# A change to a kernel

A Trainium2 kernel in raw Bass. Each change is traced through the code before it is run; then its result is given, and at the end why.

## The inputs

From the reference program:

~~~python
kernel_name = 'mk_adj_seq_d2_adj_r2_1f9991'
~~~

The reference program's inputs, by name, type and shape:

~~~text
x: float32 [16, 512, 256]
adj: int32 [16, 512, 512]
L0_gnn_Wq: float32 [2, 128, 256]
L0_gnn_bq: float32 [2, 128]
L0_gnn_Wk: float32 [2, 128, 256]
L0_gnn_bk: float32 [2, 128]
L0_gnn_Wc: float32 [2, 256, 256]
L0_gnn_ln_g: float32 [2, 256]
L0_gnn_ln_b: float32 [2, 256]
L1_gnn_Wq: float32 [256, 256]
L1_gnn_bq: float32 [256]
L1_gnn_Wk: float32 [256, 256]
L1_gnn_bk: float32 [256]
L1_gnn_Wv: float32 [256, 256]
L1_gnn_bv: float32 [256]
L1_gnn_Wo: float32 [256, 256]
L1_gnn_bo: float32 [256]
L1_gnn_gamma: float32 [256]
L1_gnn_beta: float32 [256]
~~~

## The kernel

This version passes the check below. Parts that the changes do not touch are left out, as marked.

~~~python
from contextlib import ExitStack
import concourse.bass as bass
from concourse import mybir
P = 128
NB, N, D = 16, 512, 256
F = 128
H, HD = 8, 32
NT = N // P
DC = D // P
LN_EPS = 1e-5
L0_SCALE = float(F) ** -0.5
L1_SCALE = float(HD) ** -0.5
MASKED = -1e30
ALL_MASKED = 1e28
BIG = 3e38
LOOP_SLOTS = [("H", 2, "i"), ("L", 1, "i+1"), ("H", 3, "i"), ("H", 4, "i"), ("H", 5, "i"), ("L", 0, "i+2"),
              ("H", 6, "i"), ("H", 7, "i"), ("H", 0, "i+1"), ("H", 1, "i+1")]
LOOPS = NB - 2
TAIL_SLOTS = ([("H", 2, "i"), ("L", 1, "i+1")] + [("H", h, "i") for h in range(3, 8)]
              + [("H", h, "i+1") for h in range(8)])
AHEAD = 3
LOOP_JOBS = [
    ("V", 1, "i", 0, (0, 1)), ("X", 0, "i+2", 0, (2, 2)), ("QK", 1, "i+2", 0, (4, 5)),
    ("AV", 0, "i+1", 1, (6, 7, 8, 9)), ("R", None, "i", 0, (11,)), ("OG", 1, "i", 0, (11, 13, 14)),
    ("N", None, "i+1", 1, (11,)), ("X2", 0, "i+1", 0, (14, 14)),
    ("XW", 0, "i+2", 0, (16, 17)), ("QH", 0, "i+1", 0, (19, 20)),
    ("AV", 1, "i+2", 0, (22, 23, 24, 25)), ("N", None, "i+2", 0, (27,)), ("QH", 0, "i+1", 1, (27, 28)),
    ("R", None, "i", 1, (31,)), ("OG", 0, "i", 1, (31, 33, 34)),
    ("X", 1, "i+2", 1, (30, 30)), ("QK", 1, "i+2", 1, (32, 33)), ("XW", 1, "i+2", 1, (35, 36)),
    ("WO", 0, "i", 0, (37, 38)),
]
PRO_BLOCKS = [
    ([("L", 0, 0)], [("X", 0, 0, 0), ("QK", 1, 0, 0)],
     [("XW", 0, 0, 0, (0, 0)), ("W", 1, 0, 0, (1,)), ("AV", 0, 0, 0, (2, 3, 3, 3)), ("N", None, 0, 0, (3,))]),
    ([("L", 1, 0)], [("X", 1, 0, 1), ("QK", 0, 0, 1)],
     [("XW", 1, 0, 1, (0, 0)), ("X", 0, 1, 0, (1, 1)), ("QK", 1, 1, 0, (2, 2)),
      ("AV", 0, 0, 1, (2, 3, 3, 3)), ("XW", 1, 1, 0, (3, 3)), ("N", None, 0, 1, (3,))]),
    ([("L", 0, 1)], [],
     [("X2", 0, 0, 0, (0, 0)), ("QH", 1, 0, 0, (1, 1)), ("QH", 0, 0, 1, (2, 2)),
      ("AV", 1, 1, 0, (2, 3, 3, 3)), ("N", None, 1, 0, (3,))]),
    ([("H", 0, 0), ("H", 1, 0)], [],
     [("X", 0, 1, 1, (0, 0)), ("QK", 0, 1, 1, (2, 3)), ("XW", 1, 1, 1, (4, 5))]),
]
TAIL_JOBS = [
    ("V", 1, "i", 0, (0, 1)),
    ("AV", 0, "i+1", 1, (6, 7, 8, 9)), ("R", None, "i", 0, (11,)), ("OG", 1, "i", 0, (11, 13, 14)),
    ("N", None, "i+1", 1, (11,)), ("X2", 0, "i+1", 0, (13, 13)),
    ("QH", 0, "i+1", 0, (15, 16)), ("QH", 0, "i+1", 1, (18, 19)),
    ("R", None, "i", 1, (27,)), ("OG", 1, "i", 1, (27, 29, 30)),
    ("V", 0, "i+1", 0, (31, 32)), ("WO", 1, "i", 0, (33, 34)),
    ("R", None, "i+1", 0, (43,)), ("OG", 0, "i+1", 0, (43, 45, 46)),
    ("R", None, "i+1", 1, (58,)), ("OG", 0, "i+1", 1, (59, 59, 59)), ("WO", 1, "i+1", 0, (59, 59)),
]
PARTS = {"AV": 4, "OG": 3, "R": 1, "N": 1, "W": 1}
DVE_TILES, LAST_DVE_TILES = (3,), (1, 3)
def graph_attention(nc, x, adj, l0, l1, out):
    fp32, fp16, bf16, i32 = mybir.dt.float32, mybir.dt.float16, mybir.dt.bfloat16, mybir.dt.int32
    fp32r = mybir.dt.float32r
    ALU, ACT = mybir.AluOpType, mybir.ActivationFunctionType
    x_v = x.rearrange("b (t p) d -> b p t d", p=P)
    adj_v = adj.rearrange("b (t p) k -> b p t k", p=P)
    out_v = out.rearrange("b (t p) d -> b p t d", p=P)
    ctx = ExitStack()
    with ctx:
        def sb(name, shape, dt=fp32):
            return ctx.enter_context(nc.sbuf_tensor(name, shape, dt))
        def sem(name):
            return ctx.enter_context(nc.semaphore(name))
# ... lines 69 to 71 left out
        wq1 = sb("wq1", [P, 2, DC, D], fp32r)
        wk1 = sb("wk1", [P, 2, DC, D], fp32r)
        wv1 = sb("wv1", [P, 2, DC, D], fp32r)
        wo1 = sb("wo1", [P, DC, D])
        bq0 = sb("bq0", [P, 2])
        bk0 = sb("bk0", [P, 2])
        bq1 = sb("bq1", [P, DC])
        bk1 = sb("bk1", [P, DC])
        gain_c = sb("gain_c", [P, 2, DC])
        shift_c = sb("shift_c", [P, 2, DC])
        bx1 = sb("bx1", [P, D])
        bv1 = sb("bv1", [P, D])
        bo1 = sb("bo1", [P, D])
        gain = sb("gain", [P, 3, D])
        shift = sb("shift", [P, 3, D])
# ... lines 87 to 109 left out
        y_f = sb("y_f", [P, NT, D])
# ... lines 111 to 123 left out
        minus_mean = {s: sb(f"minus_mean_{s}", [P, NT]) for s in "LF"}
        var_eps = {s: sb(f"var_eps_{s}", [P, NT]) for s in "LF"}
        rstd = {s: sb(f"rstd_{s}", [P, NT]) for s in "LF"}
        raw_flat = pt_h[:].rearrange("p h t n -> p (h t n)")
        raw, at = {}, 0
# ... lines 129 to 132 left out
        ps_s = [ctx.enter_context(nc.psum_tensor(f"ps_s{n}", [P, N], fp32)) for n in range(2)]
        ps_t = [ctx.enter_context(nc.psum_tensor(f"ps_t{n}", [P, NT, P], fp32)) for n in range(2)]
        ps_j = [[ctx.enter_context(nc.psum_tensor(f"ps_j{a}{h}", [P, N], fp32)) for h in range(2)]
                for a in range(2)]
        bounce = nc.dram_tensor("bounce", [DC, 4, HD, 4, N], fp16).ap()
        weights_in = sem("weights_in")
        ident_zero, ident_in, half_in = sem("ident_zero"), sem("ident_in"), sem("half_in")
        x_in, adj_in = sem("x_in"), sem("adj_in")
        mask0_ready, mask1_ready = sem("mask0_ready"), sem("mask1_ready")
        maskh_ready = [sem(f"maskh{r}_ready") for r in range(NT)]
        scores_done, masked, exps = sem("scores_done"), sem("masked"), sem("exps")
        transposed, copied_act, copied_dve = sem("transposed"), sem("copied_act"), sem("copied_dve")
        done = {j: sem(f"{j}_done") for j in
                ("X", "QK", "AV", "XW", "X2", "Q", "K", "V", "O", "RB", "WO")}
        xt_hi, qk_hi, xt2_hi = sem("xt_hi"), sem("qk_hi"), sem("xt2_hi")
        xt_ready, qk_ready, xw_ready = sem("xt_ready"), sem("qk_ready"), sem("xw_ready")
        xt2_ready, v_ready = sem("xt2_ready"), sem("v_ready")
        weights0_in, wide_ready = sem("weights0_in"), sem("wide_ready")
        bias_sums, bias_ready = sem("bias_sums"), sem("bias_ready")
        scaled, weights_hi, weights_ready = sem("scaled"), sem("weights_hi"), sem("weights_ready")
        hi_ready = {j: sem(f"{j}_hi_ready") for j in "QK"}
        lo_ready = {j: sem(f"{j}_lo_ready") for j in "QK"}
        bounced = [sem(f"bounced{c}") for c in range(DC)]
        stacked = [sem(f"stacked{c}") for c in range(DC)]
        rinv_ready, r_l_ready = sem("rinv_ready"), sem("r_l_ready")
        sum_f_ready, r_h_ready, r_wide_ready = sem("sum_f_ready"), sem("r_h_ready"), sem("r_wide_ready")
        rb_ready, ot_ready = sem("rb_ready"), sem("ot_ready")
        y_ready = {s: sem(f"y_ready_{s}") for s in "LF"}
        stats_ready = {s: sem(f"stats_ready_{s}") for s in "LF"}
        aggregated = {s: sem(f"aggregated_{s}") for s in "LF"}
        moments_ready = {s: sem(f"moments_ready_{s}") for s in "LF"}
        rstd_ready = {s: sem(f"rstd_ready_{s}") for s in "LF"}
        normed = {s: sem(f"normed_{s}") for s in "LF"}
        gained = {s: sem(f"gained_{s}") for s in "LF"}
        ln_done = {s: sem(f"ln_done_{s}") for s in "LF"}
        xres_ready, out_stored = sem("xres_ready"), sem("out_stored")
        waits_passed = sem("waits_passed")
        FIRST = 2
        N_WEIGHTS0_IN = 3 + 2
        N_WEIGHTS_IN = 4 + 4 + 2 + 2 * 3
        def slots_before(i):
            return sum(len(slots) for slots, _, _ in PRO_BLOCKS) + len(LOOP_SLOTS) * i
        LAST_SLOTS = slots_before(LOOPS) + len(TAIL_SLOTS) - H
        def by_dve(q, r):
            return r in (LAST_DVE_TILES if isinstance(q, int) and q >= LAST_SLOTS else DVE_TILES)
        def copied(q, r):
            mine = [t for t in range(NT) if by_dve(q, t) == by_dve(q, r)]
            before = q * (len(DVE_TILES) if by_dve(q, r) else NT - len(DVE_TILES))
            if isinstance(q, int) and q >= LAST_SLOTS:
                more = (q - LAST_SLOTS) * (len(LAST_DVE_TILES) - len(DVE_TILES))
                before += more if by_dve(q, r) else -more
            return copied_dve if by_dve(q, r) else copied_act, before + mine.index(r) + 1
        def early(count, n):
            return isinstance(count, int) and count < n
        def settle(eng):
            eng.sem_inc(waits_passed, 1)
        def program(walk, loop):
            q, last = 0, []
            for n, (slots, pre, jobs) in enumerate(PRO_BLOCKS):
                after = ("H", 2, 0) if n == len(PRO_BLOCKS) - 1 else None
                walk(block(q, slots, pre=pre, jobs=jobs, last=last, after=after))
                q += len(slots)
                last += [row[:4] for row in (*pre, *jobs)]
            def named(rows, i):
                graph_of = {"i": i, "i+1": i + 1, "i+2": i + 2}
                return [tuple(graph_of.get(v, v) if isinstance(v, str) else v for v in row) for row in rows]
            def before_loop_body(i):
                return [("WO", 0, i - 1, 0), ("XW", 1, i + 1, 1)]
            with loop(0, LOOPS) as i:
                walk(block(slots_before(i), named(LOOP_SLOTS, i), jobs=named(LOOP_JOBS, i),
                           last=before_loop_body(i), before=True, after=("H", 2, i + 1)))
            i = LOOPS
            walk(block(slots_before(i), named(TAIL_SLOTS, i), jobs=named(TAIL_JOBS, i),
                       last=before_loop_body(i), before=True))
        class block:
            def __init__(self, q0, slots, pre=(), jobs=(), last=(), before=False, after=None):
                self.q0, self.slots, self.before, self.after = q0, slots, before, after
                self.n = len(slots) * NT
# ... lines 211 to 220 left out
            def tile(self, k):
                s, r = k // NT, k % NT
                if s < len(self.slots):
                    return (self.q0 + s, r, *self.slots[s])
                return None if self.after is None else (self.q0 + s, r, *self.after)
            def tiles_at(self, k, ahead):
                first = not self.before and k == 0
                ks = range(0 if first else k + ahead, k + ahead + 1)
                return [t for t in map(self.tile, ks) if t is not None]
            def slot_of(self, kind, n, b):
                for s, (kind_, n_, b_) in enumerate(self.slots):
                    same_graph = b is b_ or (isinstance(b, int) and isinstance(b_, int) and b == b_)
                    if (kind_, n_) == (kind, n) and same_graph:
                        return self.q0 + s
                return self.q0 - 1
            def late_jobs(self, k):
                got = list(self.jobs.get(k - 1, ()))
                return got + (list(self.jobs.get(k, ())) if k >= self.n - 1 else [])
        PART_PAIRS = ((0, 0), (0, 1), (1, 0))
        split_weights = [
            [(raw["wq0"][:, l * DC * F:(l + 1) * DC * F], lambda a, l=l: wq0[:, a, l].rearrange("p c f -> p (c f)")),
             (raw["wk0"][:, l * DC * F:(l + 1) * DC * F], lambda a, l=l: wk0[:, a, l].rearrange("p c f -> p (c f)")),
             (raw["wc0"][:, l * DC * D:(l + 1) * DC * D], lambda a, l=l: wc0[:, a, l].rearrange("p c f -> p (c f)"))]
            for l in range(2)]
        split_weights[1] += [
            (raw["wq1"], lambda a: wq1[:, a].rearrange("p c f -> p (c f)")),
            (raw["wk1"], lambda a: wk1[:, a].rearrange("p c f -> p (c f)")),
            (raw["wv1"], lambda a: wv1[:, a].rearrange("p c f -> p (c f)")),
        ]
        blk = ctx.enter_context(nc.Block())
        @blk.sync
        def _(sp):
            sp.dma_start(x0[:], x_v[0]).then_inc(x_in, 16)
            for name, src in (("wq0", l0["Wq"]), ("wk0", l0["Wk"]), ("wc0", l0["Wc"])):
                sp.dma_start(raw[name].rearrange("p (l c f) -> p l c f", l=2, c=DC),
                             src.rearrange("l (c p) f -> p l c f", p=P)).then_inc(weights0_in, 16)
            for dst, src in ((bq0, l0["bq"]), (bk0, l0["bk"])):
                sp.dma_start(dst[:], src).then_inc(weights0_in, 16)
            sp.dma_start(adj_t[:], adj_v[0]).then_inc(adj_in, 16)
            for dst, src in ((raw["wq1"], l1["Wq"]), (raw["wk1"], l1["Wk"]), (raw["wv1"], l1["Wv"]),
                             (wo1[:].rearrange("p c e -> p (c e)"), l1["Wo"])):
                sp.dma_start(dst.rearrange("p (c e) -> p c e", c=DC),
                             src.rearrange("(c p) e -> p c e", p=P)).then_inc(weights_in, 16)
            for dst, src in ((bq1[:], l1["bq"]), (bk1[:], l1["bk"]),
                             (gain_c[:].rearrange("p l c -> p (l c)"), l0["g_c"]),
                             (shift_c[:].rearrange("p l c -> p (l c)"), l0["b_c"])):
                sp.dma_start(dst, src).then_inc(weights_in, 16)
            for dst, src in ((bv1, l1["bv"]), (bo1, l1["bo"])):
                sp.dma_start(dst[:], src.partition_broadcast(P)).then_inc(weights_in, 16)
            for n, (g, s) in enumerate(((l0["g"][0], l0["b"][0]), (l0["g"][1], l0["b"][1]), (l1["g"], l1["b"]))):
                sp.dma_start(gain[:, n], g.partition_broadcast(P)).then_inc(weights_in, 16)
                sp.dma_start(shift[:, n], s.partition_broadcast(P)).then_inc(weights_in, 16)
            def load_adj(b):
                sp.wait_ge(mask0_ready, b)
                settle(sp)
                sp.dma_start(adj_t[:], adj_v[b]).then_inc(adj_in, 16)
            def load_x(b):
                sp.wait_ge(y_ready["L"], 2 * (2 * (b - 1) + 1))
                settle(sp)
                sp.dma_start(x0[:], x_v[b]).then_inc(x_in, 16)
            def copy_mask1(b):
                if not early(b, 1):
                    for r in range(NT):
                        sp.wait_ge(maskh_ready[r], 16 * b)
                        settle(sp)
                sp.wait_ge(mask0_ready, b + 1)
                settle(sp)
                sp.dma_start(mask_a1[:], mask_a0[:]).then_inc(mask1_ready, 16)
            def copy_maskh(b, tiles, each):
                for r in range(NT):
                    sp.wait_ge(masked, tiles + each * (r + 1))
                    settle(sp)
                    sp.wait_ge(mask1_ready, 16 * (b + 1))
                    settle(sp)
                    sp.dma_start(mask_h[:, r], mask_a1[:, r]).then_inc(maskh_ready[r], 16)
            def stack_parts(c, b, tiles):
                for j in "QK":
                    sp.wait_ge(hi_ready[j], DC * b + c + 1)
                    settle(sp)
                    sp.wait_ge(lo_ready[j], DC * b + c + 1)
                    settle(sp)
                sp.dma_start(bounce[c].rearrange("g d a n -> (g d) a n"), parts[:, c]).then_inc(bounced[c], 16)
                sp.wait_ge(bounced[c], 16 * (b + 1))
                settle(sp)
                if not early(tiles, 1):
                    sp.wait_ge(scores_done, tiles)
                    settle(sp)
                for s in range(4):
                    qa, ka = s // 2, 2 + s % 2
                    for dst, a in ((0, qa), (1, ka)):
                        sp.dma_start(stack[HD * s:HD * s + HD, 4 * c:4 * c + 4, dst, :],
                                     bounce[c, :, :, a, :].rearrange("g d n -> d g n")).then_inc(stacked[c], 16)
# ... lines 313 to 322 left out
                load_adj(i + 2)
                stack_parts(0, i + 1, (q0 + 3) * NT)
                copy_maskh(i + 1, (q0 + 7) * NT, 1)
                copy_mask1(i + 2)
                stack_parts(1, i + 1, (q0 + 8) * NT)
            q0 = slots_before(LOOPS)
            stack_parts(0, LOOPS + 1, (q0 + 3) * NT)
            copy_maskh(LOOPS + 1, (q0 + 6) * NT, 1)
            stack_parts(1, LOOPS + 1, (q0 + 7) * NT)
        @blk.gpsimd
        def _(pool):
            pool.memset(ident[:], 1.0).then_inc(ident_zero, 1)
            pool.memset(minus_half[:], -0.5).then_inc(half_in, 1)
            pool.wait_ge(ident_zero, 1)
            pool.affine_select(out=ident[:], in_=ident[:], compare_op=ALU.is_equal, fill=0.0, base=0,
                               pattern=[[-1, P]], channel_multiplier=1).then_inc(ident_in, 1)
            def make_mask(b, tiles):
                pool.wait_ge(adj_in, 16 * (b + 1))
                pool.wait_ge(masked, tiles)
                pool.wait_ge(mask1_ready, 16 * b)
                settle(pool)
                pool.tensor_scalar(mask_a0[:], adj_t[:], 0.0, MASKED, ALU.is_equal, ALU.mult)\
                    .then_inc(mask0_ready, 1)
            def rstd_of(s, c):
                pool.wait_ge(moments_ready[s], c + 1)
                pool.tensor_tensor(rstd[s][:], var_eps[s][:], minus_half[:], ALU.pow).then_inc(rstd_ready[s], 1)
            def gain_and_shift(s, c, y, norm, dst):
                g = gain[:, norm:norm + 1, :].to_broadcast([P, NT, D])
                h = shift[:, norm:norm + 1, :].to_broadcast([P, NT, D])
                pool.tensor_tensor(dst[:], y[:], g, ALU.mult).then_inc(gained[s], 1)
                pool.wait_ge(gained[s], c + 1)
                pool.tensor_tensor(dst[:], dst[:], h, ALU.add).then_inc(ln_done[s], 1)
            def layer_norm_l0(b, l, dst):
                rstd_of("L", 2 * b + l)
                pool.wait_ge(normed["L"], 2 * b + l + 1)
                gain_and_shift("L", 2 * b + l, y_l, l, dst)
            def residual(b):
                pool.wait_ge(ln_done["L"], 2 * b + 2)
                pool.tensor_tensor(y_f[:], x2[:], bo1[:].unsqueeze(1).to_broadcast([P, NT, D]), ALU.add)\
                    .then_inc(xres_ready, 1)
            def finish(b):
                rstd_of("F", b)
                pool.wait_ge(rstd_ready["F"], b + 1)
                settle(pool)
                for t in range(NT):
                    last = pool.tensor_scalar(y_f[:, t], y_f[:, t], minus_mean["F"][:, t:t + 1],
                                              rstd["F"][:, t:t + 1], ALU.add, ALU.mult)
                last.then_inc(normed["F"], 1)
                pool.wait_ge(normed["F"], b + 1)
                gain_and_shift("F", b, y_f, 2, y_f)
                pool.wait_ge(ln_done["F"], b + 1)
                pool.dma_start(out_v[b], y_f[:]).then_inc(out_stored, 16)
                pool.wait_ge(out_stored, 16 * (b + 1))
            pool.wait_ge(weights_in, 16 * N_WEIGHTS_IN)
            layer_norm_l0(0, 0, x1)
            layer_norm_l0(0, 1, x2)
            layer_norm_l0(1, 0, x1)
            with pool.Fori(0, LOOPS) as i:
                residual(i)
                make_mask(i + 2, (slots_before(i) - 2) * NT)
                layer_norm_l0(i + 1, 1, x2)
                layer_norm_l0(i + 2, 0, x1)
                finish(i)
            residual(NB - 2)
            layer_norm_l0(NB - 1, 1, x2)
            finish(NB - 2)
            residual(NB - 1)
            finish(NB - 1)
        @blk.tensor
        def _(pe):
            def bank(pair, half, before):
                name, b, l = before or (None, None, None)
                if name == "W":
                    pe.wait_ge(bias_ready, 1)
                if name == "X":
                    pe.wait_ge(xt_ready, 2 * (2 * b + l) + half + 1)
                if name == "QK":
                    pe.wait_ge(qk_ready, 2 * (2 * b + l) + half + 1)
                if name == "XW":
                    pe.wait_ge(xw_ready, 2 * (2 * b + l) + half + 1)
                if name == "AV":
                    pe.wait_ge(y_ready["L"], 2 * (2 * b + l) + half + 1)
                if name == "X2":
                    pe.wait_ge(xt2_ready, 2 * b + half + 1)
                if name == "QH":
                    pe.wait_ge(lo_ready["QK"[half]], DC * b + l + 1)
                if name == "V":
                    pe.wait_ge(v_ready, 2 * b + half + 1)
                if name == "OG":
                    pe.wait_ge(rb_ready if half else ot_ready, FIRST + 2 * b + l + 1)
                if name == "WO":
                    pe.wait_ge(y_ready["F"], FIRST + 2 * b + half + 1)
                return ps_j[pair][half]
            def scores(q, r, kind, n, b):
# ... lines 417 to 426 left out
                else:
                    if r == 0 and n % 4 == 0:
                        pe.wait_ge(stacked[n // 4], 16 * 8 * (b + 1))
                    pe.matmul(ps_s[r % 2][:], stack[:, n, 0, r * P:(r + 1) * P], stack[:, n, 1, :],
                              start=True, stop=True).then_inc(scores_done, 1)
            def split_product(dst, lhs, rhs):
                terms = [(a, c, e) for e in range(DC) for a, c in PART_PAIRS]
                for n, (a, c, e) in enumerate(terms):
                    last = pe.matmul(dst, lhs(a, e), rhs(c, e), start=n == 0, stop=n == len(terms) - 1)
                return last
            def transposes(q, r, kind, n, b):
                pe.wait_ge(exps, NT * q + r + 1)
                if not early(NT * q + r, 2):
                    pe.wait_ge(*(copied(q, r - 2) if r >= 2 else copied(q - 1, r + 2)))
                for t in range(NT):
                    last = pe.transpose(ps_t[r % 2][:, t], probs[:, r, t * P:(t + 1) * P], ident[:])
                last.then_inc(transposed, 1)
            def job(name, pair, b, l, half, before, blk_):
                L = 2 * b + l
                if name == "W":
                    def shift_through(n, w, c0, shift_n):
                        for c in range(DC):
                            last = pe.matmul(ps_j[pair][1][:, n:n + 1], w(c)[:, c0:c0 + P],
                                             shift_c[:, shift_n, c:c + 1], start=c == 0, stop=c == DC - 1)
                        return last
                    bank(pair, 0, before)
                    bank(pair, 1, before)
                    pe.wait_ge(weights_in, 16 * N_WEIGHTS_IN)
                    pe.wait_ge(wide_ready, 1)
                    for n, w in enumerate((raw["wc0"][:, DC * D:], raw["wv1"])):
                        for c in range(DC):
                            pe.matmul(ps_j[pair][0][:, n * D:(n + 1) * D], shift_wide[:, n, c],
                                      w[:, c * D:(c + 1) * D], start=c == 0, stop=c == DC - 1)
                    for n, raw_n in enumerate(("wq0", "wk0")):
                        shift_through(n, lambda c: raw[raw_n][:, (DC + c) * F:(DC + c + 1) * F], 0, 0)
                    for n, raw_n in enumerate(("wq1", "wk1")):
                        for g in range(DC):
                            last = shift_through(2 + 2 * n + g, lambda c: raw[raw_n][:, c * D:(c + 1) * D], g * P, 1)
                    last.then_inc(bias_sums, 1)
                if name == "X":
                    if l == 0:
                        pe.wait_ge(x_in, 16 * (b + 1))
                    else:
                        pe.wait_ge(normed["L"], 2 * b + 1)
                    src = y_l if l else x0
                    out_bank = bank(pair, half, before)
                    for t in range(NT):
                        last = pe.transpose(out_bank[:, t * P:(t + 1) * P], src[:, t, half * P:(half + 1) * P], ident[:])
                    last.then_inc(done["X"], 1)
                if name == "X2":
                    pe.wait_ge(normed["L"], 2 * b + 2)
                    out_bank = bank(pair, half, before)
                    for t in range(NT):
                        last = pe.transpose(out_bank[:, t * P:(t + 1) * P], y_l[:, t, half * P:(half + 1) * P], ident[:])
                    last.then_inc(done["X2"], 1)
                if name == "QK":
                    pe.wait_ge(xt_ready, 2 * L + 2)
                    if early(L, 2) and half == 0:
                        pe.wait_ge(weights_ready, L + 1)
                    out_bank = bank(pair, half, before)
                    w = (wq0, wk0)[half]
                    last = split_product(out_bank[:], lambda a, c: w[:, a, l, c], lambda a, c: xt[:, a, c])
                    last.then_inc(done["QK"], 1)
                if name == "AV":
                    r = half
# ... lines 492 to 495 left out
                    for t in range(NT):
                        last = pe.matmul(out_bank[:, (r % 2) * D:(r % 2 + 1) * D], pt_l[:, t, r * P:(r + 1) * P],
                                         xw[:, l, t], start=t == 0, stop=t == NT - 1)
                    last.then_inc(done["AV"], 1)
                if name == "XW":
                    pe.wait_ge(xt_ready, 2 * L + 2)
                    out_bank = bank(pair, half, before)
                    for t in range(2):
                        at = (2 * half + t) * P
                        last = split_product(out_bank[:, t * D:(t + 1) * D],
                                             lambda a, c: xt[:, a, c, at:at + P], lambda a, c: wc0[:, a, l, c])
                    last.then_inc(done["XW"], 1)
                if name == "QH":
                    pe.wait_ge(xt2_ready, 2 * b + 2)
                    out_bank = bank(pair, half, before)
                    w = (wq1, wk1)[half]
                    last = split_product(out_bank[:], lambda a, c: w[:, a, c, l * P:(l + 1) * P],
                                         lambda a, c: xt2[:, a, c])
                    last.then_inc(done["QK"[half]], 1)
                if name == "V":
                    pe.wait_ge(xt2_ready, 2 * b + 2)
# ... lines 517 to 553 left out
            def walk(b_):
                for j in b_.pre:
                    job(*j, b_)
                for k in range(b_.n):
# ... lines 558 to 562 left out
                    transposes(*b_.tile(k))
# ... lines 564 to 571 left out
        def _(act):
            def exp(q, r, kind, n, b):
                tile = NT * q + r
                act.wait_ge(masked, tile + 1)
                if not early(tile, 4):
                    act.wait_ge(transposed, tile - 3)
                nm, total = (nm_l, sum_l) if kind == "L" else (nm_h, sum_h)
                act.activation(probs[:, r], masked_s[:, r], ACT.Exp, bias=nm[:, n, r:r + 1], scale=-1.0,
                               accum_out=total[:, n, r:r + 1]).then_inc(exps, 1)
            def copy_tile(q, r, kind, n, b):
                act.wait_ge(transposed, NT * q + r + 1)
                dst = (pt_l if kind == "L" else pt_h[:, n % 4])[:, :, r * P:(r + 1) * P]
                act.activation(dst, ps_t[r % 2][:], ACT.Copy).then_inc(copied_act, 1)
            def job(name, pair, b, l, half, before, blk_):
                L = 2 * b + l
                if pair is None:
                    return
                bank = ps_j[pair][half % 2][:]
                if name == "W":
                    act.wait_ge(scaled, 1)
                    for full, part in split_weights[1]:
                        act.activation(part(0), full, ACT.Copy).then_inc(weights_hi, 1)
                if name == "X":
                    act.wait_ge(done["X"], 2 * L + half + 1)
                    act.activation(xt[:, 0, half], bank, ACT.Copy).then_inc(xt_hi, 1)
                if name == "X2":
                    act.wait_ge(done["X2"], 2 * b + half + 1)
                    act.activation(xt2[:, 0, half], bank, ACT.Copy).then_inc(xt2_hi, 1)
                if name == "QK":
                    act.wait_ge(done["QK"], 2 * L + half + 1)
                    dst, bias = ((qt0, bq0), (kt0, bk0))[half]
                    act.activation(dst[:, 0], bank, ACT.Identity, bias=bias[:, l:l + 1]).then_inc(qk_hi, 1)
                if name == "XW" and l == 0:
                    act.wait_ge(done["XW"], 2 * L + half + 1)
                    act.activation(xw[:, 0, 2 * half:2 * half + 2].rearrange("p t e -> p (t e)"), bank, ACT.Copy)\
                        .then_inc(xw_ready, 1)
                if name == "QH":
                    act.wait_ge(done["QK"[half]], DC * b + l + 1)
                    if not early(b, 1):
                        act.wait_ge(bounced[l], 16 * b)
                    bias = (bq1, bk1)[half]
                    act.activation(parts[:, l, 2 * half], bank, ACT.Identity, bias=bias[:, l:l + 1])\
                        .then_inc(hi_ready["QK"[half]], 1)
                if name == "OG" and half == 2:
                    g = l
                    act.wait_ge(done["RB"], FIRST + 2 * b + g + 1)
                    act.wait_ge(ot_ready, FIRST + 2 * b + g)
                    act.activation(rb[:], ps_j[pair][1][:], ACT.Copy).then_inc(rb_ready, 1)
            def walk(b_):
                for j in b_.pre:
                    job(*j, b_)
                for k in range(b_.n):
                    for t in b_.tiles_at(k, 1):
                        exp(*t)
                    copy_now(b_, k)
                    for j in b_.late_jobs(k):
                        job(*j, b_)
            def copy_now(b_, k):
                t = b_.tile(k)
                if not by_dve(*t[:2]):
                    copy_tile(*t)
            act.sem_inc(rb_ready, FIRST)
            act.wait_ge(weights0_in, 16 * N_WEIGHTS0_IN)
            for full, part in split_weights[0]:
                act.activation(part(0), full, ACT.Copy).then_inc(weights_hi, 1)
            program(walk, act.Fori)
        @blk.vector
        def _(dve):
            def mask(q, r, kind, n, b):
                tile = NT * q + r
                dve.wait_ge(scores_done, tile + 1)
                if not early(tile, 4):
                    dve.wait_ge(exps, tile - 3)
                if kind == "L":
# ... lines 646 to 656 left out
            def copy_tile(q, r, kind, n, b):
                dve.wait_ge(transposed, NT * q + r + 1)
                dst = (pt_l if kind == "L" else pt_h[:, n % 4])[:, :, r * P:(r + 1) * P]
                dve.tensor_copy(dst, ps_t[r % 2][:]).then_inc(copied_dve, 1)
            def statistics(s, c, y, half):
                dve.wait_ge(y_ready[s], (FIRST if s == "F" else 0) + 2 * c + half + 1)
# ... lines 663 to 665 left out
                if half == 1:
# ... lines 667 to 673 left out
                    dve.tensor_scalar(var_eps[s][:], moments[s][:, :, 1], LN_EPS, None, ALU.add)\
                        .then_inc(moments_ready[s], 1)
            def low_part(dst, full, high, ready):
                dve.tensor_tensor(dst, full, high, ALU.subtract).then_inc(ready, 1)
            def low_weights(n):
                for m, (full, part) in enumerate(split_weights[n]):
                    dve.wait_ge(weights_hi, n * len(split_weights[0]) + m + 1)
                    last = dve.tensor_tensor(part(1), full, part(0).bitcast(fp32), ALU.subtract)
                last.then_inc(weights_ready, 1)
            def make_mask(b):
                dve.wait_ge(adj_in, 16 * (b + 1))
                if b:
                    dve.wait_ge(mask1_ready, 16 * b)
                dve.tensor_scalar(mask_a0[:], adj_t[:], 0.0, MASKED, ALU.is_equal, ALU.mult)\
                    .then_inc(mask0_ready, 1)
            def job(name, pair, b, l, half, before, blk_):
                L = 2 * b + l
                if name == "W":
                    dve.wait_ge(weights_in, 16 * N_WEIGHTS_IN)
                    dve.tensor_copy(shift_wide[:], shift_c[:].unsqueeze(3).to_broadcast([P, 2, DC, P]))\
                        .then_inc(wide_ready, 1)
                    dve.wait_ge(bias_sums, 1)
                    sums, wide_sums = ps_j[pair][1], ps_j[pair][0]
                    dve.tensor_tensor(bq0[:, 1:2], bq0[:, 1:2], sums[:, 0:1], ALU.add)
                    dve.tensor_tensor(bk0[:, 1:2], bk0[:, 1:2], sums[:, 1:2], ALU.add)
                    dve.tensor_tensor(bq1[:], bq1[:], sums[:, 2:4], ALU.add)
                    dve.tensor_tensor(bk1[:], bk1[:], sums[:, 4:6], ALU.add)
                    dve.tensor_copy(bx1[:], wide_sums[:, 0:D])
                    dve.tensor_tensor(bv1[:], bv1[:], wide_sums[:, D:2 * D], ALU.add).then_inc(bias_ready, 1)
                    for c in range(DC):
                        for raw_n, width in (("wq0", F), ("wk0", F), ("wc0", D)):
                            w = raw[raw_n][:, (DC + c) * width:(DC + c + 1) * width]
                            dve.tensor_scalar(w, w, gain_c[:, 0, c:c + 1], None, ALU.mult)
                        for raw_n in ("wq1", "wk1", "wv1"):
                            w = raw[raw_n][:, c * D:(c + 1) * D]
                            last = dve.tensor_scalar(w, w, gain_c[:, 1, c:c + 1], None, ALU.mult)
                    last.then_inc(scaled, 1)
                    low_weights(1)
                    return
                if name == "N":
                    dve.wait_ge(rstd_ready["L"], L + 1)
                    for t in range(NT):
                        last = dve.tensor_scalar(y_l[:, t], y_l[:, t], minus_mean["L"][:, t:t + 1],
                                                 rstd["L"][:, t:t + 1], ALU.add, ALU.mult)
                    last.then_inc(normed["L"], 1)
                    return
                if name == "R":
                    g = l
                    G = 2 * b + g
                    dve.wait_ge(exps, NT * (blk_.slot_of("H", 4 * g + 3, b) + 1))
                    heads = slice(4 * g, 4 * g + 4)
                    dve.scalar_tensor_tensor(sum_f[:], nm_h[:, heads], ALL_MASKED, sum_h[:, heads],
                                             ALU.is_lt, ALU.mult).then_inc(sum_f_ready, 1)
                    dve.wait_ge(sum_f_ready, G + 1)
                    dve.reciprocal(r_h[:], sum_f[:]).then_inc(r_h_ready, 1)
# ... lines 729 to 743 left out
                if name == "QK":
                    dve.wait_ge(qk_hi, 2 * L + half + 1)
                    dst, bias = ((qt0, bq0), (kt0, bk0))[half]
                    dve.scalar_tensor_tensor(dst[:, 1], bank, bias[:, l:l + 1], dst[:, 0].bitcast(fp32),
                                             ALU.add, ALU.subtract).then_inc(qk_ready, 1)
                if name == "XW" and l == 1:
                    dve.wait_ge(done["XW"], 2 * L + half + 1)
                    dve.tensor_tensor(xw[:, 1, nts], two, bx1[:].unsqueeze(1).to_broadcast([P, 2, D]), ALU.add)\
                        .then_inc(xw_ready, 1)
                if name == "AV" and half % 2 == 1:
                    if half == 1:
                        dve.wait_ge(done["AV"], NT * L + 2)
                        dve.reciprocal(rinv_l[:], sum_l[:, l]).then_inc(rinv_ready, 1)
                        dve.wait_ge(rinv_ready, L + 1)
                        dve.scalar_tensor_tensor(r_l[:], nm_l[:, l], ALL_MASKED, rinv_l[:], ALU.is_lt,
                                                 ALU.mult).then_inc(r_l_ready, 1)
                        dve.wait_ge(r_l_ready, L + 1)
                        if not early(L, 1):
# ... lines 762 to 764 left out
                        else:
                            dve.wait_ge(ln_done["L"], 2 * b + 1)
                    dve.wait_ge(done["AV"], NT * L + half + 1)
                    src = x1 if l else x0
                    for t in range(2):
# ... lines 770 to 785 left out
                if name == "OG" and half == 2:
                    g = l
                    dve.wait_ge(done["O"], 2 * (2 * b + g + 1))
                    dve.wait_ge(rb_ready, FIRST + 2 * b + g + 1)
                    dve.tensor_tensor(ot[:, g], ps_j[pair][0][:], rb[:], ALU.mult).then_inc(ot_ready, 1)
                if name == "WO":
                    dve.wait_ge(done["WO"], 2 * b + half + 1)
                    dve.wait_ge(xres_ready, b + 1)
                    dve.tensor_tensor(y_f[:, nts], two, y_f[:, nts], ALU.add).then_inc(y_ready["F"], 1)
                    statistics("F", b, y_f, half)
            def walk(b_):
# ... lines 797 to 800 left out
                for k in range(b_.n):
                    for t in b_.tiles_at(k, 2):
                        mask(*t)
                    t = b_.tile(k)
                    if by_dve(*t[:2]):
                        copy_tile(*t)
                    for j in b_.late_jobs(k):
                        job(*j, b_)
            dve.sem_inc(y_ready["F"], FIRST)
            dve.sem_inc(ot_ready, FIRST)
            dve.wait_ge(weights0_in, 16 * N_WEIGHTS0_IN)
            low_weights(0)
            make_mask(0)
            program(walk, dve.Fori)
def kernel(**inputs):
    import numpy as _np
    import concourse.bacc as _bacc
    from concourse import mybir as _mybir
    from concourse.bass_utils import run_bass_kernel_spmd as _run
    nc = _bacc.Bacc("TRN2", target_bir_lowering=False, num_devices=1)
    arrays = {}
    def dram(name, a):
        a = _np.ascontiguousarray(a)
        arrays[name] = a
        return nc.dram_tensor(name, a.shape, _mybir.dt.from_np(a.dtype), kind="ExternalInput").ap()
    def arr(name):
        return _np.asarray(inputs[name])
    x = dram("x_dram", arr("x"))
    adj = dram("adj_dram", arr("adj"))
    l0 = {
        "Wq": dram("l0_wq", arr("L0_gnn_Wq").transpose(0, 2, 1)),
        "Wk": dram("l0_wk", arr("L0_gnn_Wk").transpose(0, 2, 1)),
        "Wc": dram("l0_wc", arr("L0_gnn_Wc").transpose(0, 2, 1)),
        "bq": dram("l0_bq", arr("L0_gnn_bq").T),
        "bk": dram("l0_bk", arr("L0_gnn_bk").T),
        "g": dram("l0_g", arr("L0_gnn_ln_g")),
        "g_c": dram("l0_g_columns", arr("L0_gnn_ln_g").reshape(2 * DC, P).T),
        "b_c": dram("l0_b_columns", arr("L0_gnn_ln_b").reshape(2 * DC, P).T),
        "b": dram("l0_b", arr("L0_gnn_ln_b")),
    }
    l1 = {
        "Wq": dram("l1_wq", arr("L1_gnn_Wq")),
        "Wk": dram("l1_wk", arr("L1_gnn_Wk")),
        "Wv": dram("l1_wv", arr("L1_gnn_Wv")),
        "Wo": dram("l1_wo", arr("L1_gnn_Wo")),
        "bq": dram("l1_bq", arr("L1_gnn_bq").reshape(2, 128).T),
        "bk": dram("l1_bk", arr("L1_gnn_bk").reshape(2, 128).T),
        "bv": dram("l1_bv", arr("L1_gnn_bv")),
        "bo": dram("l1_bo", arr("L1_gnn_bo")),
        "g": dram("l1_g", arr("L1_gnn_gamma")),
        "b": dram("l1_b", arr("L1_gnn_beta")),
    }
    out = nc.dram_tensor("out_dram", arrays["x_dram"].shape, _mybir.dt.float32, kind="ExternalOutput").ap()
    graph_attention(nc, x, adj, l0, l1, out)
    r = _run(nc, [arrays], core_ids=[0])
    return r.results[0]["out_dram"]
~~~

## The check

Each version is built for the chip and then run in the instruction-level simulator with its race detector on. The run must end, and the outputs must be finite and agree with the reference within bounds. A version can fail by a data race, a semaphore race, a deadlock, NaN or inf, wrong values, a read of memory that it has not written, or a refusal by the build. The simulator fills memory that was never written with NaN and refuses most reads of bytes that still belong to an earlier tile. The race detector takes semaphore waits and drains, with what follows from them, as order. Queue order serves between TensorE's matmuls and transposes, except in the row-tile case below; on another engine it does not order a compute instruction's write after an earlier compute instruction's read, whatever the distance. It also counts as data races, when nothing orders them, two engines on one PSUM bank and 32-partition quadrant, reads included; two matmuls from different row tiles of one tiling mode into one bank and quadrant; and two Pool instructions in which different Q7 cores both read or both write the same 16 partitions, the cores being counted from each operand's start partition. A wait on an engine's compute instruction covers its earlier compute instructions. Most reads of SBUF or PSUM bytes last written under another tensor's name are refused, padding included.

## Change 1, to the kernel above

~~~diff
--- before.py
+++ after.py
@@ -30,16 +30,16 @@
     ("WO", 0, "i", 0, (37, 38)),
 ]
 PRO_BLOCKS = [
-    ([("L", 0, 0)], [("X", 0, 0, 0), ("QK", 1, 0, 0)],
-     [("XW", 0, 0, 0, (0, 0)), ("W", 1, 0, 0, (1,)), ("AV", 0, 0, 0, (2, 3, 3, 3)), ("N", None, 0, 0, (3,))]),
+    ([("L", 0, 0)], [("X", 0, 0, 0), ("S", 1, 0, 0), ("QK", 0, 0, 0)],
+     [("XW", 1, 0, 0, (0, 0)), ("W", None, 0, 0, (1,)), ("AV", 0, 0, 0, (2, 3, 3, 3)), ("N", None, 0, 0, (3,))]),
     ([("L", 1, 0)], [("X", 1, 0, 1), ("QK", 0, 0, 1)],
-     [("XW", 1, 0, 1, (0, 0)), ("X", 0, 1, 0, (1, 1)), ("QK", 1, 1, 0, (2, 2)),
-      ("AV", 0, 0, 1, (2, 3, 3, 3)), ("XW", 1, 1, 0, (3, 3)), ("N", None, 0, 1, (3,))]),
+     [("XW", 1, 0, 1, (0, 0)), ("AV", 0, 0, 1, (2, 3, 3, 3)), ("X", 1, 1, 0, (3, 3)), ("N", None, 0, 1, (3,)),
+      ("X2", 0, 0, 0, (3, 3)), ("QK", 1, 1, 0, (3, 3)), ("QH", 0, 0, 0, (3, 3)), ("XW", 1, 1, 0, (3, 3)),
+      ("QH", 0, 0, 1, (3, 3))]),
     ([("L", 0, 1)], [],
-     [("X2", 0, 0, 0, (0, 0)), ("QH", 1, 0, 0, (1, 1)), ("QH", 0, 0, 1, (2, 2)),
-      ("AV", 1, 1, 0, (2, 3, 3, 3)), ("N", None, 1, 0, (3,))]),
+     [("AV", 1, 1, 0, (2, 3, 3, 3)), ("N", None, 1, 0, (3,))]),
     ([("H", 0, 0), ("H", 1, 0)], [],
-     [("X", 0, 1, 1, (0, 0)), ("QK", 0, 1, 1, (2, 3)), ("XW", 1, 1, 1, (4, 5))]),
+     [("X", 1, 1, 1, (0, 0)), ("QK", 0, 1, 1, (2, 3)), ("XW", 1, 1, 1, (4, 5))]),
 ]
 TAIL_JOBS = [
     ("V", 1, "i", 0, (0, 1)),
@@ -51,7 +51,7 @@
     ("R", None, "i+1", 0, (43,)), ("OG", 0, "i+1", 0, (43, 45, 46)),
     ("R", None, "i+1", 1, (58,)), ("OG", 0, "i+1", 1, (59, 59, 59)), ("WO", 1, "i+1", 0, (59, 59)),
 ]
-PARTS = {"AV": 4, "OG": 3, "R": 1, "N": 1, "W": 1}
+PARTS = {"AV": 4, "OG": 3, "R": 1, "N": 1, "S": 1, "W": 1}
 DVE_TILES, LAST_DVE_TILES = (3,), (1, 3)
 def graph_attention(nc, x, adj, l0, l1, out):
     fp32, fp16, bf16, i32 = mybir.dt.float32, mybir.dt.float16, mybir.dt.bfloat16, mybir.dt.int32
@@ -147,7 +147,7 @@
         xt_hi, qk_hi, xt2_hi = sem("xt_hi"), sem("qk_hi"), sem("xt2_hi")
         xt_ready, qk_ready, xw_ready = sem("xt_ready"), sem("qk_ready"), sem("xw_ready")
         xt2_ready, v_ready = sem("xt2_ready"), sem("v_ready")
-        weights0_in, wide_ready = sem("weights0_in"), sem("wide_ready")
+        weights0_in, biases_in, wide_ready = sem("weights0_in"), sem("biases_in"), sem("wide_ready")
         bias_sums, bias_ready = sem("bias_sums"), sem("bias_ready")
         scaled, weights_hi, weights_ready = sem("scaled"), sem("weights_hi"), sem("weights_ready")
         hi_ready = {j: sem(f"{j}_hi_ready") for j in "QK"}
@@ -165,11 +165,12 @@
         normed = {s: sem(f"normed_{s}") for s in "LF"}
         gained = {s: sem(f"gained_{s}") for s in "LF"}
         ln_done = {s: sem(f"ln_done_{s}") for s in "LF"}
-        xres_ready, out_stored = sem("xres_ready"), sem("out_stored")
+        xres_ready, last_rows, out_stored = sem("xres_ready"), sem("last_rows"), sem("out_stored")
         waits_passed = sem("waits_passed")
         FIRST = 2
-        N_WEIGHTS0_IN = 3 + 2
-        N_WEIGHTS_IN = 4 + 4 + 2 + 2 * 3
+        N_WEIGHTS0_IN = 2 + 3 + 3
+        N_BIASES_IN = 5
+        N_WEIGHTS_IN = 2 + 2 * 3
         def slots_before(i):
             return sum(len(slots) for slots, _, _ in PRO_BLOCKS) + len(LOOP_SLOTS) * i
         LAST_SLOTS = slots_before(LOOPS) + len(TAIL_SLOTS) - H
@@ -251,22 +252,21 @@
         @blk.sync
         def _(sp):
             sp.dma_start(x0[:], x_v[0]).then_inc(x_in, 16)
+            for dst, src in ((gain_c[:].rearrange("p l c -> p (l c)"), l0["g_c"]),
+                             (shift_c[:].rearrange("p l c -> p (l c)"), l0["b_c"])):
+                sp.dma_start(dst, src).then_inc(weights0_in, 16)
             for name, src in (("wq0", l0["Wq"]), ("wk0", l0["Wk"]), ("wc0", l0["Wc"])):
                 sp.dma_start(raw[name].rearrange("p (l c f) -> p l c f", l=2, c=DC),
                              src.rearrange("l (c p) f -> p l c f", p=P)).then_inc(weights0_in, 16)
-            for dst, src in ((bq0, l0["bq"]), (bk0, l0["bk"])):
-                sp.dma_start(dst[:], src).then_inc(weights0_in, 16)
+            for name, src in (("wq1", l1["Wq"]), ("wk1", l1["Wk"]), ("wv1", l1["Wv"])):
+                sp.dma_start(raw[name].rearrange("p (c e) -> p c e", c=DC),
+                             src.rearrange("(c p) e -> p c e", p=P)).then_inc(weights0_in, 16)
+            for dst, src in ((bq0, l0["bq"]), (bk0, l0["bk"]), (bq1, l1["bq"]), (bk1, l1["bk"])):
+                sp.dma_start(dst[:], src).then_inc(biases_in, 16)
             sp.dma_start(adj_t[:], adj_v[0]).then_inc(adj_in, 16)
-            for dst, src in ((raw["wq1"], l1["Wq"]), (raw["wk1"], l1["Wk"]), (raw["wv1"], l1["Wv"]),
-                             (wo1[:].rearrange("p c e -> p (c e)"), l1["Wo"])):
-                sp.dma_start(dst.rearrange("p (c e) -> p c e", c=DC),
-                             src.rearrange("(c p) e -> p c e", p=P)).then_inc(weights_in, 16)
-            for dst, src in ((bq1[:], l1["bq"]), (bk1[:], l1["bk"]),
-                             (gain_c[:].rearrange("p l c -> p (l c)"), l0["g_c"]),
-                             (shift_c[:].rearrange("p l c -> p (l c)"), l0["b_c"])):
-                sp.dma_start(dst, src).then_inc(weights_in, 16)
-            for dst, src in ((bv1, l1["bv"]), (bo1, l1["bo"])):
-                sp.dma_start(dst[:], src.partition_broadcast(P)).then_inc(weights_in, 16)
+            sp.dma_start(bv1[:], l1["bv"].partition_broadcast(P)).then_inc(biases_in, 16)
+            sp.dma_start(wo1[:], l1["Wo"].rearrange("(c p) e -> p c e", p=P)).then_inc(weights_in, 16)
+            sp.dma_start(bo1[:], l1["bo"].partition_broadcast(P)).then_inc(weights_in, 16)
             for n, (g, s) in enumerate(((l0["g"][0], l0["b"][0]), (l0["g"][1], l0["b"][1]), (l1["g"], l1["b"]))):
                 sp.dma_start(gain[:, n], g.partition_broadcast(P)).then_inc(weights_in, 16)
                 sp.dma_start(shift[:, n], s.partition_broadcast(P)).then_inc(weights_in, 16)
@@ -329,6 +329,10 @@
             stack_parts(0, LOOPS + 1, (q0 + 3) * NT)
             copy_maskh(LOOPS + 1, (q0 + 6) * NT, 1)
             stack_parts(1, LOOPS + 1, (q0 + 7) * NT)
+            for t in range(NT):
+                sp.wait_ge(last_rows, t + 1)
+                sp.dma_start(out_v[NB - 1][:, t], y_f[:, t]).then_inc(out_stored, 16)
+            sp.wait_ge(out_stored, 16 * (NB - 1 + NT))
         @blk.gpsimd
         def _(pool):
             pool.memset(ident[:], 1.0).then_inc(ident_zero, 1)
@@ -387,12 +391,12 @@
             layer_norm_l0(NB - 1, 1, x2)
             finish(NB - 2)
             residual(NB - 1)
-            finish(NB - 1)
+            rstd_of("F", NB - 1)
         @blk.tensor
         def _(pe):
             def bank(pair, half, before):
                 name, b, l = before or (None, None, None)
-                if name == "W":
+                if name == "S":
                     pe.wait_ge(bias_ready, 1)
                 if name == "X":
                     pe.wait_ge(xt_ready, 2 * (2 * b + l) + half + 1)
@@ -443,7 +447,7 @@
                 last.then_inc(transposed, 1)
             def job(name, pair, b, l, half, before, blk_):
                 L = 2 * b + l
-                if name == "W":
+                if name == "S":
                     def shift_through(n, w, c0, shift_n):
                         for c in range(DC):
                             last = pe.matmul(ps_j[pair][1][:, n:n + 1], w(c)[:, c0:c0 + P],
@@ -451,7 +455,7 @@
                         return last
                     bank(pair, 0, before)
                     bank(pair, 1, before)
-                    pe.wait_ge(weights_in, 16 * N_WEIGHTS_IN)
+                    pe.wait_ge(weights0_in, 16 * N_WEIGHTS0_IN)
                     pe.wait_ge(wide_ready, 1)
                     for n, w in enumerate((raw["wc0"][:, DC * D:], raw["wv1"])):
                         for c in range(DC):
@@ -474,6 +478,8 @@
                         last = pe.transpose(out_bank[:, t * P:(t + 1) * P], src[:, t, half * P:(half + 1) * P], ident[:])
                     last.then_inc(done["X"], 1)
                 if name == "X2":
+                    if early(b, 1) and half == 0:
+                        pe.wait_ge(weights_in, 16 * N_WEIGHTS_IN)
                     pe.wait_ge(normed["L"], 2 * b + 2)
                     out_bank = bank(pair, half, before)
                     for t in range(NT):
@@ -584,13 +590,18 @@
                 act.activation(dst, ps_t[r % 2][:], ACT.Copy).then_inc(copied_act, 1)
             def job(name, pair, b, l, half, before, blk_):
                 L = 2 * b + l
-                if pair is None:
-                    return
-                bank = ps_j[pair][half % 2][:]
+                if name == "S":
+                    act.wait_ge(weights0_in, 16 * N_WEIGHTS0_IN)
+                    for full, part in split_weights[0]:
+                        act.activation(part(0), full, ACT.Copy).then_inc(weights_hi, 1)
+                    act.wait_ge(biases_in, 16 * N_BIASES_IN)
                 if name == "W":
                     act.wait_ge(scaled, 1)
                     for full, part in split_weights[1]:
                         act.activation(part(0), full, ACT.Copy).then_inc(weights_hi, 1)
+                if pair is None:
+                    return
+                bank = ps_j[pair][half % 2][:]
                 if name == "X":
                     act.wait_ge(done["X"], 2 * L + half + 1)
                     act.activation(xt[:, 0, half], bank, ACT.Copy).then_inc(xt_hi, 1)
@@ -631,9 +642,6 @@
                 if not by_dve(*t[:2]):
                     copy_tile(*t)
             act.sem_inc(rb_ready, FIRST)
-            act.wait_ge(weights0_in, 16 * N_WEIGHTS0_IN)
-            for full, part in split_weights[0]:
-                act.activation(part(0), full, ACT.Copy).then_inc(weights_hi, 1)
             program(walk, act.Fori)
         @blk.vector
         def _(dve):
@@ -688,10 +696,12 @@
                     .then_inc(mask0_ready, 1)
             def job(name, pair, b, l, half, before, blk_):
                 L = 2 * b + l
-                if name == "W":
-                    dve.wait_ge(weights_in, 16 * N_WEIGHTS_IN)
+                if name == "S":
+                    dve.wait_ge(weights0_in, 16 * N_WEIGHTS0_IN)
                     dve.tensor_copy(shift_wide[:], shift_c[:].unsqueeze(3).to_broadcast([P, 2, DC, P]))\
                         .then_inc(wide_ready, 1)
+                    low_weights(0)
+                    dve.wait_ge(biases_in, 16 * N_BIASES_IN)
                     dve.wait_ge(bias_sums, 1)
                     sums, wide_sums = ps_j[pair][1], ps_j[pair][0]
                     dve.tensor_tensor(bq0[:, 1:2], bq0[:, 1:2], sums[:, 0:1], ALU.add)
@@ -700,6 +710,8 @@
                     dve.tensor_tensor(bk1[:], bk1[:], sums[:, 4:6], ALU.add)
                     dve.tensor_copy(bx1[:], wide_sums[:, 0:D])
                     dve.tensor_tensor(bv1[:], bv1[:], wide_sums[:, D:2 * D], ALU.add).then_inc(bias_ready, 1)
+                    make_mask(0)
+                if name == "W":
                     for c in range(DC):
                         for raw_n, width in (("wq0", F), ("wk0", F), ("wc0", D)):
                             w = raw[raw_n][:, (DC + c) * width:(DC + c + 1) * width]
@@ -709,6 +721,7 @@
                             last = dve.tensor_scalar(w, w, gain_c[:, 1, c:c + 1], None, ALU.mult)
                     last.then_inc(scaled, 1)
                     low_weights(1)
+                if name in "SW":
                     return
                 if name == "N":
                     dve.wait_ge(rstd_ready["L"], L + 1)
@@ -808,10 +821,15 @@
                         job(*j, b_)
             dve.sem_inc(y_ready["F"], FIRST)
             dve.sem_inc(ot_ready, FIRST)
-            dve.wait_ge(weights0_in, 16 * N_WEIGHTS0_IN)
-            low_weights(0)
-            make_mask(0)
             program(walk, dve.Fori)
+            for t in range(NT):
+                dve.scalar_tensor_tensor(y_f[:, t], y_f[:, t], minus_mean["F"][:, t:t + 1], gain[:, 2],
+                                         ALU.add, ALU.mult).then_inc(normed["F"], 1)
+            dve.wait_ge(rstd_ready["F"], NB)
+            for t in range(NT):
+                dve.wait_ge(normed["F"], NB - 1 + t + 1)
+                dve.scalar_tensor_tensor(y_f[:, t], y_f[:, t], rstd["F"][:, t:t + 1], shift[:, 2],
+                                         ALU.mult, ALU.add).then_inc(last_rows, 1)
 def kernel(**inputs):
     import numpy as _np
     import concourse.bacc as _bacc
~~~

### Trace

1. The diff, hunk by hunk.
- PRO_BLOCKS: `S` joins block 0's pre on pair 1, QK(0,0) moves to pair 0, and `W` gets pair None. In block 1, X(1,0), X2, QK and both QH stand at k=3. X(1,1) moves to pair 1.
- PARTS gains `S`. New semaphores are `biases_in` and `last_rows`. Constants become 8, 5 and 8.
- SP: load order and semaphores change, and the last graph is stored in four row DMAs.
- Pool: `finish(NB - 1)` shrinks to `rstd_of("F", NB - 1)`.
- PE: `S` takes the bias sums, and X2 waits for `weights_in`.
- ACT: the layer-0 weight split moves into `S`, and the `pair is None` return moves below `W`.
- DVE: the old `W` is split into `S` and `W`, `make_mask(0)` moves into `S`, and a tail normalises graph 15.

2. Do the load counts match? `weights0_in` has gain_c and shift_c, three layer-0 weights and three layer-1 weights: 8. `biases_in` has bq0, bk0, bq1, bk1 and bv1: 5. `weights_in` has wo1, bo1 and six gain/shift rows: 8. All waits ask for the full 16-fold counts, so no partial count is trusted. The destination `wo1[:]` is [128,2,256], as the rearranged source is.

3. Who waits for what lost its old wait?
- PE reads wo1 only in WO, and X2 for b=0 half 0 first does `pe.wait_ge(weights_in, 16 * N_WEIGHTS_IN)`.
- Pool still waits for `weights_in` before gain, shift and bo1.
- ACT and DVE both wait for `biases_in` before QK reads bq0 or bk0.
- bv1 is read and rewritten by DVE in `S` after that wait.
- gain_c and shift_c fall under `weights0_in`. These reads close.

4. Block 0, queue by queue. PE runs X, S, QK; ACT and DVE serve X, S, QK. PE's `S` needs `wide_ready`, which DVE gives before anything else in `S`. DVE's `low_weights(0)` needs `weights_hi` 1..3 from ACT's `S`, which waits only for DMA. DVE then waits for `bias_sums`. PE's QK waits for `weights_ready` 1, already given. There is no cycle.

PE's XW(0,0) on pair 1 has `S` as its previous user, so it waits for `bias_ready` before rewriting the banks DVE reads. The row expansion in `__init__` is left out, but it takes a pre row's count from PARTS and a row's previous user from the row lists.

5. Does in-place scaling hit a pending read? `W` scales the second layer-0 halves and the layer-1 weights wq1, wk1 and wv1. PE's readers ended before `bias_sums`, for which DVE waited in `S`. ACT's `split_weights[0]` reads only the l=0 halves. ACT's `W` runs with pair None, since the return stands below it, and waits for `scaled`. PE's QK(0,1) waits for `weights_ready` 2, which orders later H copies into pt_h after the raw reads. DVE's `name in "SW"` returns for S and W, and no other printed job name is a substring of it.

6. Bias columns. DVE writes bq0[:,1:2] while ACT may read bq0[:,0:1]: different bytes. QK(0,1), QH and XW(0,1) follow PE's wait for `bias_ready`, so their ACT and DVE readers inherit the order.

7. Block 1 at k=3. PE goes AV parts, X(1,0), X2, QK(1,0), QH0, XW(1,0), QH1. X(1,0) on pair 1 waits for `xw_ready` 3 and 4 from XW(0,1). DVE finishes X before N; N depends on AV statistics and Pool, neither of which needs X2. X2 waits for `normed["L"]` 2. QH waits for `xt2_ready` 2. Pair 0 goes QK, AV, X2, QH0, QH1, each with its `bank` wait.

X(1,0) still needs x_in 32; load_x(1) waits for `y_ready` 2, met in block 0, and X now comes later than before. `xw_ready` passes from DVE (L=1) to ACT (L=2) behind PE's wait for 4, so its increments stay in order. No deadlock shows.

8. Blocks 2 and 3 and loop entry. AV(1,0) on pair 1 follows XW(1,0). X(1,1) on pair 1 follows AV, under `y_ready`. QK(1,1) on pair 0 follows QH1 under `lo_ready`. XW(1,1) remains the last user of pair 1, as `before_loop_body` names it. QK(1,1) remains the last of pair 0, and L scores for graph 1 need its `qk_ready`.

9. `make_mask(0)` stands before DVE's QK in the queue. `mask` waits for `scores_done`, and its first scores use operands that DVE's QK produces after the mask, so a later wait carries the order. The exact lines of `scores` and `mask` are partly left out.

10. Tail semaphores. DVE increments `normed["F"]` from 15 to 19. Could one meet Pool's wait for 15 in `finish(14)`? WO(15) waits for `xres_ready` 16, issued by Pool only after `finish(14)` has waited for the store. So no. The second loop waits for 16, 17, 18, 19. SP's stores follow `last_rows` 1..4 and end at 16*(15+4)=304. Pool's wait for 240 passed before the last `rstd_ready`, so SP's increments cannot meet it.

11. Tail arithmetic and operands. (y − mean)·gain, then ·rstd + shift, equals the old chain. All operands are SBUF at partition 0; scalars are [128,1]. gain[:,2] is covered through earlier Pool waits. rstd is covered by `dve.wait_ge(rstd_ready["F"], NB)`.

12. Who orders minus_mean["F"] before the first tail loop? The last DVE job is WO half 1, which ends with `statistics("F", 15, y_f, 1)`. Its final printed instruction is the var_eps `tensor_scalar`, with `.then_inc(moments_ready[s], 1)`. The next DVE instruction is `scalar_tensor_tensor(y_f[:, t], y_f[:, t], minus_mean["F"][:, t:t + 1], ...)`.

The replaced path was on Pool: `rstd_of` waited for `moments_ready`, then `finish` waited for `rstd_ready`. The new first loop has neither; the `rstd_ready` wait comes after it. The minus_mean write itself is in left-out lines. The named statistics semaphores are `stats_ready`, `aggregated` and `moments_ready`, and the last is attached to the final instruction; none is named for minus_mean.

The Trainium skill's VectorE page warns that a [P,1] statistic used as the next op's scalar operand is read stale without a semaphore, and that an intervening op removes it. Here at most the small var_eps op seems to intervene. The check takes waits and drains as order and credits queue order only to TensorE, so this read after write stands unordered.

13. The y_f rewrite after the statistics' reads: `aggregated` would cover those reads if waited for, but its lines are left out. The y_f sums themselves are covered by the `y_ready["F"]` wait in `statistics`.

14. Weighing. Prologue reordering, counts and the tail's semaphores close. The likely failure is the unordered read of minus_mean["F"] in the first tail loop, a data race on DVE. The doubt is whether the detector accepts the one intervening instruction, or a left-out line orders it. The forecast is a data race, with a sizeable chance of passing.

Verdict before the run: it fails with a data race (chance of passing: 45 in 100).

### Result

The version failed with a data race.

~~~text
RaceCondition: Single-core race (core 0)
READ(minus_mean_F) without proper synchronization with prior op WRITE(minus_mean_F) which is DVE instruction #2725, but this READ is only synchronized with DVE instructions through #2724.
Prior Instruction I-5003 : DVE TensorScalarPtr wait:S[aggregated_F]>=16 out=[dt.float32@minus_mean_F_set:[[4, 128], [1, 4]]] in=[dt.float32@moments_F_set:[[8, 128], [2, 4]], -1] op0=AluOpType.mult reverse0=False op1=AluOpType.bypass reverse1=False apply_transpose=False is_tensor_scalar_addr=False is_scalar_tensor_tensor=False is_tensor_tensor_scan=False negate_second_output=False 
Current Instruction I-5005 : DVE TensorScalarPtr out=[dt.float32@y_f_set:[[1024, 128], [1, 256]]] in=[dt.float32@y_f_set:[[1024, 128], [1, 256]], dt.float32@minus_mean_F_set:[[4, 128], [1, 1]], dt.float32@gain_set+512:[[768, 128], [1, 256]]] op0=AluOpType.add reverse0=False op1=AluOpType.mult reverse1=False apply_transpose=False is_tensor_scalar_addr=False is_scalar_tensor_tensor=True is_tensor_tensor_scan=False negate_second_output=False  update:S[normed_F]++1
~~~

## Trying a fix

Step 12 found this fault: the message's write I-5003 is DVE instruction #2725, and the tail's read I-5005 of `minus_mean_F` is ordered only through #2724. A DVE wait on `moments_ready["F"]` at NB, incremented by the later `var_eps` instruction, covers #2725 without waiting for Pool.

~~~diff
--- before.py
+++ after.py
@@ -823,4 +823,5 @@
             dve.sem_inc(ot_ready, FIRST)
             program(walk, dve.Fori)
+            dve.wait_ge(moments_ready["F"], NB)
             for t in range(NT):
                 dve.scalar_tensor_tensor(y_f[:, t], y_f[:, t], minus_mean["F"][:, t:t + 1], gain[:, 2],
~~~

Each graph adds one to `moments_ready["F"]`, so NB is reached only by graph 15, whose `var_eps` instruction stands before the wait and cannot deadlock on it. The wait covers the minus_mean write and the earlier reads of `y_f`. The second loop keeps its `rstd_ready` and `normed` waits. The remaining risk is a hidden fault in the last stores or in wrong output values, but steps 10 and 11 close those counts and the arithmetic, so a pass is likely. Chance of passing: 90 in 100.

The patched version stopped with an error in the simulator.

~~~text
RuntimeError: Attempt to update semaphore #178 out_stored but it's being used by a software dma
~~~

### A second try, on top of the first

The run no longer reports the read of `minus_mean_F`, so the first fault is gone and another that it hid now shows. The message says that semaphore #178, `out_stored`, is updated although a software DMA uses it. Pool's `finish` increments it through `pool.dma_start(out_v[b], y_f[:])` for graphs 0 to 14, ending at 240. The change made SP increment the same semaphore in its four row stores, which are hardware-generated DMAs. Step 10 checked the sum 304 and the order, which do not help: the owner is what is refused. SP needs a semaphore of its own, counting only its four stores to 16 * NT, or 64. This keeps the row stores on SP. No other printed semaphore is incremented by a Pool DMA.

~~~diff
--- before.py
+++ after.py
@@ -167,4 +167,5 @@
         ln_done = {s: sem(f"ln_done_{s}") for s in "LF"}
         xres_ready, last_rows, out_stored = sem("xres_ready"), sem("last_rows"), sem("out_stored")
+        rows_stored = sem("rows_stored")
         waits_passed = sem("waits_passed")
         FIRST = 2
@@ -332,6 +333,6 @@
             for t in range(NT):
                 sp.wait_ge(last_rows, t + 1)
-                sp.dma_start(out_v[NB - 1][:, t], y_f[:, t]).then_inc(out_stored, 16)
-            sp.wait_ge(out_stored, 16 * (NB - 1 + NT))
+                sp.dma_start(out_v[NB - 1][:, t], y_f[:, t]).then_inc(rows_stored, 16)
+            sp.wait_ge(rows_stored, 16 * NT)
         @blk.gpsimd
         def _(pool):
~~~

Pool's DMAs become the only users of `out_stored`, and `rows_stored` gathers four times 16 from SP alone, so its wait for 64 is met only when all four rows have landed. Pool's own wait for 240 already covers graphs 0 to 14. One semaphore more is needed, and number 178 suggests room below 256. A fault in the last stores or in the output values could still show, but none is visible in the printed lines. Chance of passing: 91 in 100.

The patched version passed the check.

The run passed with both patches in, so it confirms the order before the tail's first read and the separate count for SP's row stores; the patched version was not run on a chip. Together they cure both faults. What is given up is one semaphore. The row stores stay on SP.

## Why change 1 failed

The deciding rule is the check's: waits and drains order, and DVE queue order does not. Before the change Pool did this step. Its `rstd_of` waited for `moments_ready`, which sits on the later var_eps instruction and so covers the minus_mean write, and `finish` then waited for `rstd_ready`. The change kept that second wait only before the second DVE loop.

The second rule comes from the second message: a semaphore that a software DMA uses cannot also be updated from elsewhere. Before the change every store was issued from Pool, so `out_stored` had one kind of user. A correct total and a safe order do not satisfy this rule.

On the chip, the VectorE page of the Trainium skill measured a [P,1] statistic read stale by the very next op, and says one intervening DVE op removes it. The var_eps instruction stands between the two here, so whether the first fault would do harm there is unclear, and it was not run. For the second, the DMA page of the Trainium skill asks for a dedicated DMA semaphore that is 0 at its first DMA use. `out_stored` was shared and stood at 240 when SP first used it, while `rows_stored` starts at 0. What a chip would do with the shared semaphore was not run either.

The trace in hindsight. Step 12 decided the first failure. It rested partly on the left-out write of minus_mean; the message confirms that write and shows that no left-out line ordered the pair. It also settles step 14's doubt: the one intervening op does not satisfy the detector.

Step 10's count and order for `out_stored` were not what failed, but they did not settle whether Pool and SP may share it. Step 14 then said that the tail's semaphores close, which the second run contradicts, and the first try's forecast, which took the counts of step 10 as closing the last stores, missed the same point. Step 11's cover of `gain` through Pool holds: the patched version passed without a wait on `weights_in` in DVE's tail.

To carry over. When work moves from one engine to the engine that produced its operands, list the waits the old consumer made and check that each moved read still stands after a wait that covers the write of what it reads; on DVE, program order alone does not order a statistic before its use as a scalar. When a DMA moves from Pool to SP, give it a semaphore that no software DMA uses, even where the total and the order come out right.
